# A change to a kernel

A Trainium2 kernel in raw Bass. Each change is traced through the code before it is run; then its result is given, and at the end why.

## The inputs

From the reference program:

~~~python
kernel_name = 'mk_lm_tower_d1_tok_ids256_r4_a6a9c9'
~~~

The reference program's inputs, by name, type and shape:

~~~text
x: int32 [4, 512]
L0_tok_emb_table: float32 [50257, 5, 64]
L0_attn_wq: float32 [1024, 64]
L0_attn_wkv: float32 [128, 64]
L0_attn_wo: float32 [64, 1024]
L0_attn_q_norm_w: float32 [64]
L0_attn_k_norm_w: float32 [64]
L0_ffn_sW1: float32 [64, 64]
L0_ffn_sb1: float32 [64]
L0_ffn_sW2: float32 [64, 128]
L0_ffn_sb2: float32 [128]
L0_ffn_sW3: float32 [128, 64]
L0_ffn_sb3: float32 [64]
L0_ffn_eW1: float32 [4, 64, 128]
L0_ffn_eb1: float32 [4, 128]
L0_ffn_eW2: float32 [4, 128, 64]
L0_ffn_eb2: float32 [4, 64]
L0_ffn_eW3: float32 [4, 64, 64]
L0_ffn_eb3: float32 [4, 64]
L0_ffn_gW: float32 [64, 4]
L0_ffn_gb: float32 [4]
~~~

## The kernel

This version passes the check below. Parts that the changes do not touch are left out, as marked.

~~~python
import concourse.bass as bass
import concourse.mybir as mybir
import numpy as np
from contextlib import ExitStack
FP32 = mybir.dt.float32
I32 = mybir.dt.int32
ALU = mybir.AluOpType
ACT = mybir.ActivationFunctionType
AX = mybir.AxisListType
B, S, D = 4, 512, 64
C = 5
H = 16
PAIRS = H // 2
P = 128
TILES = S // P
SLOTS = S // P
WIN = 2 * P
E, EH1, EH2, SH1, SH2 = 4, 128, 64, 64, 128
# ... lines 19 to 25 left out
EARLY, EARLY_W = _columns([("ident", P), ("trig", S), ("k_cos", TILES * D), ("k_sin", TILES * D),
                           ("swap_sign", D), ("qn", D), ("kn", D), ("ident2", D)])
LATE, LATE_W = _columns([("wo", PAIRS * D), ("eW2", E * EH2), ("sW3", D), ("eW3", 2 * P), ("eb1", E),
                         ("eb2", 2), ("sb2", 1), ("sb1", 1), ("eb3", E * D), ("sb3", D), ("before", E * E)])
W64, W64_W = _columns([("wq", H * D), ("wkv", 2 * D), ("sW1", SH1), ("eW1", E * EH1), ("sW2", SH2), ("gW", E)])
NORM = {what: i for i, what in enumerate([("x", 0), ("x", 1), ("x", 2), ("f", 0), ("x", 3), ("f", 1), ("f", 2),
                                          ("f", 3)])}
def build(nc, tok, table, early_d, late_d, w64_d, gb_d, out):
    with ExitStack() as ctx:
        def sb(name, shape, dt=FP32):
            return ctx.enter_context(nc.sbuf_tensor(name, shape, dt))
        def sem(name):
            return ctx.enter_context(nc.semaphore(name))
        idx = sb("idx", [P, B * SLOTS], I32)
        emb = sb("emb", [P, B, 2 * SLOTS, C * D])
        early = sb("early", [P, EARLY_W])
        late = sb("late", [P, LATE_W])
        w64 = sb("w64", [D + 1, W64_W])
        ones = sb("ones", [P, D])
        gs = sb("gs", [P, D])
# ... lines 46 to 50 left out
        stat = sb("stat", [P, 8, SLOTS])
        xT = sb("xT", [D, S])
        fxT = sb("fxT", [D + 1, S])
        kq = sb("kq", [P, 4, TILES, D])
        kstat = sb("kstat", [P, 5, TILES])
        ktok = sb("ktok", [P, TILES, 2, D])
        kst = [sb(f"kst{i}", [P, S]) for i in range(2)]
        v = [sb(f"v{i}", [P, TILES, D]) for i in range(2)]
        qsq = [sb(f"qsq{i}", [P, H, D]) for i in range(2)]
        qstat = [sb(f"qstat{i}", [P, 5, H]) for i in range(2)]
        qs = [sb(f"qs{i}", [P, TILES, H, 2, D]) for i in range(2)]
        qst = [sb(f"qst{i}", [P, S]) for i in range(4)]
        pT = [sb(f"pT{i}", [P, 2, 4 * WIN - P]) for i in range(2)]
        pS = [sb(f"pS{i}", [P, 2, TILES - 1, P]) for i in range(2)]
        oT = sb("oT", [P, PAIRS, S])
# ... lines 66 to 69 left out
        yT = reuse(0, 0, S)
# ... lines 71 to 73 left out
        gcmp = reuse(0, 4 * S, 3 * SLOTS * E * E).rearrange("p (i j e f) -> p i j e f", i=3, j=SLOTS, e=E)
        wb = reuse(1, 0, SLOTS * E * D).rearrange("p (j e d) -> p j e d", e=E, d=D)
        base = reuse(1, SLOTS * E * D, 5 * SLOTS * D).rearrange("p (i j d) -> p i j d", i=5, d=D)
        he1 = reuse(2, 0, E * S).rearrange("p (e s) -> p e s", s=S)
        fsum = reuse(2, E * S, 2 * SLOTS * D).rearrange("p (i j d) -> p i j d", i=2, d=D)
        eo2 = sb("eo2", [P, SLOTS, E, D])
        ge = sb("ge", [P, 8, SLOTS, E])
        gw = [sb(f"gw{i}", [P, SLOTS, E]) for i in range(2)]
        gst = sb("gst", [P, 6, SLOTS])
        bank = [ctx.enter_context(nc.psum_tensor(f"bank{i}", [P, 512], FP32)) for i in range(8)]
        QP0, QP1, QT, OP, DN = bank[0], bank[1], bank[2], bank[6], bank[7]
        SC = bank[3:5]
        def ffn_bank(f, stage):
            if f == B - 1:
# ... lines 88 to 95 stand in the diff
        def lc(name, rows=P):
            o, w = LATE[name]
            return late[0:rows, o:o + w]
        def wc(name, rows=D):
            o, w = W64[name]
            return w64[0:rows, o:o + w]
        ident = ec("ident")
        s_idx = sem("s_idx")
        s_halo0 = [sem(f"s_halo0_{b}") for b in range(B)]
        s_emb = [sem(f"s_emb{b}") for b in range(B)]
        s_halo = [sem(f"s_halo{b}") for b in range(B)]
        s_early = sem("s_early")
# ... lines 108 to 113 stand in the diff
        s_xT = sem("s_xT")
# ... lines 115 to 120 stand in the diff
        s_kst = sem("s_kst")
        s_q = sem("s_q")
        s_qsq = sem("s_qsq")
        s_qs = sem("s_qs")
        s_qd = sem("s_qd")
        s_qt = sem("s_qt")
        s_qst = sem("s_qst")
# ... lines 128 to 134 left out
        s_qsum = sem("s_qsum")
        s_oT = sem("s_oT")
        s_yTp = sem("s_yTp")
        s_yT = sem("s_yT")
        s_y = sem("s_y")
        s_h = sem("s_h")
# ... lines 141 to 143 left out
        s_f2r = sem("s_f2r")
# ... lines 145 to 153 left out
        s_l3 = sem("s_l3")
# ... lines 155 to 162 left out
        HALF_W = [2 * WIN, WIN + P]
        @block.sync
        def _(sp):
            sp.dma_start(idx[:, :], tok).then_inc(s_idx, 16)
# ... lines 167 to 177 stand in the diff
            sp.wait_ge(s_out, 16 * B)
        @block.gpsimd
        def _(pool):
            pool.memset(ones[:, :], 1.0).then_inc(s_ones, 1)
            pool.wait_ge(s_ones, 1)
            pool.memset(fxT[D:D + 1, :], 1.0).then_inc(s_ones, 1)
            pool.wait_ge(s_ones, 2)
# ... lines 185 to 191 left out
            def strided(first, step, count):
                return bass.AP(tensor=first.tensor, offset=first.offset,
                               ap=[first.ap[0], [step, count], first.ap[-1]])
            def mask(n):
                own = pT[n % 2][:, :, 0:(TILES - 1) * WIN].rearrange("p h (t w) -> p h t w", w=WIN)
                for hh in range(2):
                    pool.wait_ge(s_p, 4 * n + 2 * hh + 2)
                    blocks = strided(pT[n % 2][:, hh, 0:P], WIN, TILES)
                    pool.affine_select(out=blocks, in_=blocks, compare_op=ALU.is_ge, fill=0.0, base=0,
                                       pattern=[[0, TILES], [1, P]], channel_multiplier=-1).then_inc(s_m, 1)
                    pool.wait_ge(s_m, 4 * n + 2 * hh + 1)
                    blocks = own[:, hh, :, P:WIN]
                    pool.affine_select(out=blocks, in_=blocks, compare_op=ALU.is_ge, fill=0.0, base=0,
                                       pattern=[[0, TILES - 1], [-1, P]], channel_multiplier=1).then_inc(s_m, 1)
# ... lines 206 to 208 left out
                    nxt = strided(pT[n % 2][:, hh, WIN:WIN + P], WIN, TILES - 1)
                    pool.tensor_tensor(pS[n % 2][:, hh], nxt, own[:, hh, :, P:WIN], ALU.add).then_inc(s_ps, 1)
                    pool.wait_ge(s_ps, 2 * n + hh + 1)
            def base_steps(f, steps):
                weight = gw[f % 2][:, :, :].unsqueeze(3).broadcast_to([P, SLOTS, E, D])
                b3 = lc("eb3").rearrange("p (e d) -> p e d", d=D).unsqueeze(1).broadcast_to([P, SLOTS, E, D])
                sb3 = lc("sb3").unsqueeze(1).broadcast_to([P, SLOTS, D])
                for i in steps:
                    if i == 0:
                        pool.wait_ge(s_gwt, f + 1)
                        if f:
                            pool.wait_ge(s_fin, f)
                        pool.tensor_tensor(wb[:, :, :, :], weight, b3, ALU.mult).then_inc(s_base, 1)
                    else:
                        x, y = [(wb[:, :, 0, :], wb[:, :, 1, :]), (wb[:, :, 2, :], wb[:, :, 3, :]),
# ... lines 224 to 232 stand in the diff
                        base_steps(b - 2, range(1, 6))
            base_steps(B - 2, range(1, 6))
# ... lines 235 to 242 stand in the diff
                act.activation(xT[:, :].rearrange("d (p j) -> d p j", j=SLOTS), src, ACT.Copy).then_inc(s_xT, 1)
            def keep_fxT(f):
                act.wait_ge(s_xTp, NORM["f", f] + 1)
                if f == 0:
                    act.wait_ge(s_ones, 2)
                    act.wait_ge(s_late, 16)
                else:
                    act.wait_ge(s_f1, (E + 1) * f)
                act.activation(fxT[0:D, :], ffn_bank(f, "T")[0:D, :], ACT.Copy).then_inc(s_fxT, 1)
            def relu_first(f, i):
                act.wait_ge(s_f1, (E + 1) * f + i + 1)
# ... lines 254 to 259 left out
                act.activation(dst, ffn_bank(f, f"F{i}")[0:rows, :], ACT.Relu,
                               bias=lc("sb1", SH1) if i == 0 else lc("eb1")[:, i - 1:i]).then_inc(s_f1r, 1)
            def relu_second(f, i):
# ... lines 263 to 265 left out
                act.activation(hs2[:, :] if i == 0 else he2[:, i - 1, :], ffn_bank(f, f"S{i}")[:, :], ACT.Relu,
                               bias=lc("sb2") if i == 0 else lc("eb2")[:, i - 1:i]).then_inc(s_f2r, 1)
# ... lines 268 to 273 left out
            def ffn_middle(f, slot):
                if f >= 0:
                    if slot == 6:
                        relu_first(f, 1)
                    elif slot == 7:
                        relu_first(f, 4)
                        relu_second(f, 0)
            def ffn_end(f, slot):
                if f >= 0:
                    if slot == 4:
                        keep_fxT(f)
                    elif slot == 5:
                        relu_first(f, 0)
                        gate_exp(f)
                    elif slot == 6:
                        weight_exp(f)
                        relu_first(f, 2)
                        relu_first(f, 3)
# ... lines 292 to 308 stand in the diff
            roots = [0]
            def root(st):
                roots[0] += 1
                act.wait_ge(s_sum, roots[0])
                act.activation(st[:, 3, :], st[:, 1, :], ACT.Ln).then_inc(s_log, 1)
                act.wait_ge(s_log, roots[0])
                act.activation(st[:, 2, :], st[:, 3, :], ACT.Exp, scale=-0.5).then_inc(s_root, 1)
# ... lines 316 to 321 stand in the diff
                    if slot == 1:
                        root(kstat)
                    elif 3 <= slot <= 6:
                        root(qstat[(slot - 3) % 2])
            def end(b, slot):
                if b < B:
                    if slot == 0:
                        keep_xT(b)
                    elif slot == 6:
                        keep_kst(b)
                    if 3 <= slot <= 6:
                        copy_q(b, slot - 3)
                    if 2 <= slot <= 5:
                        square_q(b, slot - 2)
            def near_reciprocal(n):
                act.wait_ge(s_pv, n + 1)
                if n:
                    act.wait_ge(s_oT, n)
                act.activation(r0[:, :], DN[:, :], ACT.Ln).then_inc(s_ln, 1)
                act.wait_ge(s_ln, n + 1)
                act.activation(r0[:, :], r0[:, :], ACT.Exp, scale=-1.0).then_inc(s_r0, 1)
            def keep_yT(b):
# ... lines 344 to 362 stand in the diff
                for half in range(2):
                    u = 4 * n + 2 * hh + half
                    act.wait_ge(s_sc, u + 1)
                    w = HALF_W[half]
                    act.activation(pT[n % 2][:, hh, 2 * WIN * half:2 * WIN * half + w],
                                   SC[u % 2][:, 0:w], ACT.Exp, bias=shift[:, 1:2]).then_inc(s_p, 1)
            for b in range(B):
                for p in range(PAIRS):
                    n = b * PAIRS + p
# ... lines 372 to 377 stand in the diff
                    exps(n, 1)
                    inverse_roots(b + 1, p)
# ... lines 380 to 385 stand in the diff
            f = B - 1
            root(stat)
            keep_fxT(f)
            relu_first(f, 0)
# ... lines 390 to 399 left out
        def _(dve):
            links, roots = [0], [0]
            def link(ins):
                links[0] += 1
                ins.then_inc(s_dve, 1)
                dve.wait_ge(s_dve, links[0])
            def ask_root(ins):
                roots[0] += 1
                ins.then_inc(s_sum, 1)
                return roots[0]
            def spread(x, n):
                return x.unsqueeze(2).broadcast_to([P, x.shape[-1], n])
# ... lines 412 to 415 left out
            def deviation():
                link(dve.tensor_tensor(sq[:, :, :], xc[:, :, :], xc[:, :, :], ALU.mult))
                link(dve.reduce_sum(stat[:, 0, :], sq[:, :, :], AX.X))
                return ask_root(dve.tensor_scalar(stat[:, 1, :], stat[:, 0, :], D * LN_EPS, None, ALU.add))
            def refine(asked, st):
                dve.wait_ge(s_root, asked)
                link(dve.tensor_tensor(st[:, 0, :], st[:, 2, :], st[:, 2, :], ALU.mult))
                link(dve.tensor_tensor(st[:, 0, :], st[:, 0, :], st[:, 1, :], ALU.mult))
                link(dve.scalar_tensor_tensor(st[:, 4, :], st[:, 0, :], 3.0, st[:, 2, :], ALU.subtract, ALU.mult))
            def norm_scale(asked, n):
                refine(asked, stat)
                if n:
                    dve.wait_ge(s_xTp, n)
                dve.scalar_tensor_tensor(xn[:, :, :], xc[:, :, :], -0.5 * float(D) ** 0.5, spread(stat[:, 4, :], D),
                                         ALU.mult, ALU.mult).then_inc(s_xn, 1)
            def embed(b):
                dve.wait_ge(s_emb[b], 16 * SLOTS)
                dve.wait_ge(s_halo[b], 16)
                dve.wait_ge(s_halo0[b], 16)
                rows = emb[:, b, :, :].rearrange("p k c -> p (k c)")
                shifted = bass.AP(tensor=rows.tensor, offset=rows.offset,
                                  ap=[rows.ap[0], [C * D, SLOTS], [1, D], [C * D + D, C]])
                link(dve.reduce_sum(h[:, b, :, :], shifted, AX.X))
                centre(h[:, b, :, :])
                return deviation()
# ... lines 441 to 446 stand in the diff
                ins = dve.tensor_copy(kq[:, 0], kv[:, :, 0:D])
                ins.then_inc(s_kv_read, 1)
                dve.wait_ge(s_kv_read, 2 * b + 2)
# ... lines 450 to 493 stand in the diff
                    asked["x"] = embed(b + 1)
                if b < B:
                    if slot == 0:
                        norm_scale(asked["x"], NORM["x", b])
# ... lines 498 to 504 stand in the diff
            def gate_max(f):
                dve.wait_ge(s_g, f + 1)
                logits = ffn_bank(f, "G")[:, 0:SLOTS * E].rearrange("p (j e) -> p j e", e=E)
                ins = dve.tensor_copy(ge[:, 7], logits)
                ins.then_inc(s_gc, 1)
                dve.wait_ge(s_gc, f + 1)
                link(dve.reduce_max(gst[:, 0, :], ge[:, 7], AX.X))
                dve.tensor_tensor(ge[:, 0], ge[:, 7], spread(gst[:, 0, :], E), ALU.subtract).then_inc(s_gx, 1)
            def gate_probabilities(f):
                dve.wait_ge(s_ge, f + 1)
                link(dve.reduce_sum(gst[:, 1, :], ge[:, 1], AX.X))
                link(dve.reciprocal(gst[:, 4, :], gst[:, 1, :]))
                link(dve.tensor_tensor(ge[:, 2], ge[:, 1], spread(gst[:, 4, :], E), ALU.mult))
                link(dve.reduce_max(gst[:, 2, :], ge[:, 2], AX.X))
                dve.tensor_tensor(ge[:, 3], ge[:, 2], spread(gst[:, 2, :], E), ALU.subtract).then_inc(s_gp, 1)
                dve.wait_ge(s_gp, f + 1)
            def gate_ranks(f):
                if f == 0:
                    dve.wait_ge(s_late, 16)
                mine = ge[:, 2].unsqueeze(3).broadcast_to([P, SLOTS, E, E])
                other = ge[:, 2].unsqueeze(2).broadcast_to([P, SLOTS, E, E])
                link(dve.tensor_tensor(gcmp[:, 0], other, mine, ALU.is_gt))
# ... lines 527 to 532 left out
            def gate_weights(f):
# ... lines 534 to 539 left out
                dve.tensor_tensor(gw[f % 2][:, :, :], ge[:, 5], spread(gst[:, 5, :], E), ALU.mult).then_inc(s_gwt, 1)
                dve.wait_ge(s_gwt, f + 1)
            def weigh_experts(f):
                for i in range(2):
                    dve.wait_ge(s_f3, 3 * f + i + 1)
                    ins = dve.tensor_tensor(
# ... lines 546 to 548 left out
                    ins.then_inc(s_l3, 1)
                dve.wait_ge(s_l3, 3 * f + 2)
            def finish(f):
# ... lines 552 to 554 left out
                dve.tensor_tensor(fsum[:, 1], ffn_bank(f, "L0")[:, 0:SLOTS * D].rearrange("p (j d) -> p j d", d=D),
                                  base[:, 4], ALU.add).then_inc(s_l3, 1)
                dve.wait_ge(s_l3, 3 * f + 3)
                dve.tensor_tensor(h[:, f, :, :], fsum[:, 0], fsum[:, 1], ALU.add).then_inc(s_fin, 1)
# ... lines 559 to 573 left out
            def ffn_end(b, slot):
                f = b - 1 if slot >= 2 else b - 2
                if f >= 0:
                    if slot == 1:
                        finish(f)
                    elif slot == 2:
                        centre(h[:, f, :, :])
                    elif slot == 6:
                        gate_ranks(f)
            def rotate(n):
# ... lines 584 to 586 left out
                dve.tensor_tensor(qst[n % 4][:, :], QT[:, :], ec("trig"), ALU.mult).then_inc(s_qst, 1)
            def divide(n):
                dve.wait_ge(s_r0, n + 1)
                link(dve.tensor_tensor(nw[:, :], DN[:, :], r0[:, :], ALU.mult))
                link(dve.scalar_tensor_tensor(nw[:, :], nw[:, :], 2.0, r0[:, :], ALU.subtract, ALU.mult))
                b = n // PAIRS
                if b:
                    dve.wait_ge(s_yTp, b)
                dve.scalar_tensor_tensor(oT[:, n % PAIRS, :], OP[:, :], -1.0, nw[:, :],
# ... lines 596 to 603 stand in the diff
            link(dve.tensor_scalar(sq[:, 1, :], gs[:, :], -1.0, None, ALU.mult))
            link(dve.tensor_tensor(sq[:, 0, :], gs[:, :], sq[:, 1, :], ALU.max))
# ... lines 606 to 620 stand in the diff
                for p in range(PAIRS):
                    n = b * PAIRS + p
                    last_of_all = n == B * PAIRS - 1
                    if not last_of_all:
                        rotate(2 * n + 2)
                    if p == 2 and b:
                        add_y(b - 1)
# ... lines 628 to 637 stand in the diff
            f = B - 1
            weigh_experts(f - 1)
            divide(B * PAIRS - 1)
            finish(f - 1)
            add_y(f)
            dve.wait_ge(s_h, B)
            centre(h[:, f, :, :])
            norm_scale(deviation(), NORM["f", f])
# ... lines 646 to 652 left out
        def _(pe):
            def transpose_x(kind, b):
                n = NORM[kind, b]
                pe.wait_ge(s_xn, n + 1)
                if n == 0:
                    pe.wait_ge(s_early, 16)
                elif kind == "x":
                    pe.wait_ge(s_kst, b)
                    if b > 2:
                        pe.wait_ge(s_f2r, 3 * (b - 3) + 1)
                elif b:
                    pe.wait_ge(s_l3, 3 * b if b < B - 1 else 3 * b - 2)
                dst = QP0 if kind == "x" else ffn_bank(b, "T")
                for j in range(SLOTS):
                    last = pe.transpose(dst[0:D, j * P:(j + 1) * P], xn[:, j, :], ident)
                last.then_inc(s_xTp, 1)
            def project_kv(b):
                pe.wait_ge(s_xT, b + 1)
                pe.wait_ge(s_w64, 32)
                for t in range(TILES):
# ... lines 673 to 692 stand in the diff
            def end(b, slot):
                if b < B:
                    if slot == 0:
                        transpose_x("x", b)
                    elif 2 <= slot <= 5:
                        project_q(b, slot - 2)
                    elif slot == 6:
# ... lines 700 to 707 stand in the diff
                    src = qs[b % 2][:, t, head].rearrange("p a d -> p (a d)")
                    last = pe.transpose(QT[:, t * P:(t + 1) * P], src, ident)
                last.then_inc(s_qt, 1)
            def scores(n):
                if n % H == 0:
                    pe.wait_ge(s_kst, n // H + 1)
                pe.wait_ge(s_qst, n + 1)
                for half in range(2):
                    u = 2 * n + half
                    if u >= 2:
                        pe.wait_ge(s_p, u - 1)
                    bk = SC[u % 2]
                    for kt, c, w in HALVES[half]:
                        for odd in range(2):
                            o = D * odd
                            seen = slice(o, min(o + P + D, w))
                            last = pe.matmul(bk[o:o + D, c + seen.start:c + seen.stop],
                                             kst[n // H % 2][:, kt * P + o:kt * P + o + D],
                                             qst[n % 4][:, kt * P + seen.start:kt * P + seen.stop],
                                             start=True, stop=True, skip_group_check=True)
                    last.then_inc(s_sc, 1)
            def weigh(n):
                if n % PAIRS == 0:
                    pe.wait_ge(s_kv_read, 2 * (n // PAIRS) + 1)
                pe.wait_ge(s_m, 4 * n + 4)
                if n:
                    pe.wait_ge(s_oT, n)
                for t in range(TILES):
                    w = WIN if t < TILES - 1 else P
                    for hh in range(2):
                        pe.matmul(OP[D * hh:D * hh + D, t * P:t * P + w], v[n // PAIRS % 2][:, t, :],
                                  pT[n % 2][:, hh, t * WIN:t * WIN + w],
                                  start=(t == 0), stop=(t == TILES - 1), skip_group_check=True)
                for hh in range(2):
                    pe.matmul(DN[D * hh:D * hh + D, 0:P], ones[:, :], pT[n % 2][:, hh, 0:P], start=True, stop=False,
                              skip_group_check=True)
                pe.wait_ge(s_ps, 2 * n + 2)
                for hh in range(2):
                    last = pe.matmul(DN[D * hh:D * hh + D, P:S], ones[:, :],
# ... lines 747 to 770 stand in the diff
                for j in range(SLOTS):
                    last = pe.matmul(bk[:, j * E:(j + 1) * E], fxT[:, j * P:(j + 1) * P], wc("gW", D + 1),
                                     start=True, stop=True)
                last.then_inc(s_g, 1)
            def first(f, i):
                bk = ffn_bank(f, f"F{i}")
# ... lines 777 to 783 stand in the diff
                elif i == 2:
                    pe.wait_ge(s_l3, 3 * f)
                if i == 0:
                    last = pe.matmul(bk[0:SH1, :], wc("sW1"), fxT[0:D, :], start=True, stop=True)
                else:
                    last = pe.matmul(bk[:, :], wc("eW1")[:, (i - 1) * EH1:i * EH1], fxT[0:D, :], start=True, stop=True)
                last.then_inc(s_f1, 1)
            def second(f, i):
                bk = ffn_bank(f, f"S{i}")
                pe.wait_ge(s_f1r, (E + 1) * f + (1, 3, 5)[i])
                if f < B - 1 and i == 0:
                    pe.wait_ge(s_kst, min(f + 3, B))
                elif f < B - 1 and i == 1:
                    pe.wait_ge(s_f1r, (E + 1) * (f + 1))
                if f == B - 1 and i == 1:
                    pe.wait_ge(s_gc, B)
                if i == 0:
                    last = pe.matmul(bk[:, :], wc("sW2", SH1), hs1[:, :], start=True, stop=True)
                for k in range(2 if i else 0):
                    e = 2 * (i - 1) + k
                    last = pe.matmul(bk[D * k:D * k + D, :], lc("eW2")[:, e * EH2:(e + 1) * EH2],
                                     he1[:, e, :], start=True, stop=True)
                last.then_inc(s_f2, 1)
            def third(f, i):
                bk = ffn_bank(f, f"L{i}")
                pe.wait_ge(s_f2r, 3 * f + i + 1)
                if i == 0:
                    pe.wait_ge(s_l3, 3 * f + 1)
                for j in range(SLOTS):
                    if i == 0:
                        last = pe.matmul(bk[:, j * D:(j + 1) * D], hs2[:, j * P:(j + 1) * P], lc("sW3"),
                                         start=True, stop=True)
                    else:
                        last = pe.matmul(bk[:, j * P:(j + 1) * P], he2[:, i - 1, j * P:(j + 1) * P],
                                         lc("eW3")[:, (i - 1) * P:i * P], start=True, stop=True)
                last.then_inc(s_f3, 1)
            def ffn_middle(b, slot):
                f = b - 1 if slot >= 2 else b - 2
                if f >= 0:
# ... lines 823 to 825 left out
                    elif slot == 5:
                        gates(f)
                    elif slot == 6:
                        first(f, 1)
                    elif slot == 7:
                        first(f, 4)
                        second(f, 0)
            def ffn_end(b, slot):
                f = b - 1 if slot >= 2 else b - 2
                if f >= 0:
                    if slot == 0:
                        third(f, 0)
                    elif slot == 4:
                        transpose_x("f", f)
                    elif slot == 5:
                        first(f, 0)
                    elif slot == 6:
                        first(f, 2)
                        first(f, 3)
# ... lines 845 to 864 stand in the diff
                        output_T(b - 1)
                    ffn_middle(b, p)
                    scores(2 * n + 1)
                    if n + 1 < B * PAIRS:
# ... lines 869 to 874 stand in the diff
                    ffn_end(b, p)
# ... lines 876 to 886 stand in the diff
            first(f, 2)
            second(f, 0)
            first(f, 3)
# ... lines 890 to 895 left out
def _tables():
# ... lines 897 to 899 left out
    cos, sin = np.repeat(np.cos(theta), 2, 1), np.repeat(np.sin(theta), 2, 1)
    sign = np.tile(np.array([-1.0, 1.0], f32), D // 2)
    by_tile = lambda a: a.reshape(TILES, P, D).transpose(1, 0, 2).reshape(P, TILES * D)
    e = np.arange(E)
    return {
        "ident": np.eye(P, dtype=f32), "trig": np.concatenate([cos.T, sin.T], 0),
        "k_cos": by_tile(cos), "k_sin": by_tile(sin * sign),
        "swap_sign": np.tile(-sign, (P, 1)), "ident2": np.tile(np.eye(D, dtype=f32), (2, 1)),
        "before": np.tile((e[None, :] < e[:, None]).astype(f32).reshape(1, E * E), (P, 1)),
# ... lines 909 to 916 left out
def kernel(**inputs):
# ... lines 918 to 922 left out
    early = _pack(EARLY, EARLY_W, P, {**{k: t[k] for k in ("ident", "trig", "k_cos", "k_sin", "swap_sign", "ident2")},
# ... lines 924 to 927 left out
    late = _pack(LATE, LATE_W, P, {
# ... lines 929 to 933 left out
    w64 = _pack(W64, W64_W, D, {
# ... lines 935 to 949 left out
~~~

## The check

Each version is built for the chip and then run in the instruction-level simulator with its race detector on. The run must end, and the outputs must be finite and agree with the reference within bounds. A version can fail by a data race, a semaphore race, a deadlock, NaN or inf, wrong values, a read of memory that it has not written, or a refusal by the build. The simulator fills memory that was never written with NaN and refuses most reads of bytes that still belong to an earlier tile.

## Change 1, to the kernel above

~~~diff
--- before.py
+++ after.py
@@ -88,8 +88,14 @@
                 return bank[{"T": 0, "G": 2, "F0": 3, "F1": 4, "F2": 5, "F3": 6, "F4": 7,
                              "S0": 0, "S1": 2, "S2": 3, "L1": 4, "L2": 5, "L0": 6}[stage]]
             return {"F3": QP1, "S0": QP0, "S2": QP1, "L2": QP1}.get(stage, bank[5])
-        def q_banks(b, t):
-            return [(bank[0], bank[1]), (bank[3], bank[4]), (bank[5], bank[6]), (bank[7], bank[2])][t if b == 0 else 0]
+        def y_banks(b):
+            return (QT, QP0) if b == B - 1 else (QP1, QP1)
+        def unit(b, t, half):
+            return TILES * half + t if b == 0 else 2 * TILES * b + 2 * t + half
+        def q_bank(b, t, half):
+            if b == 0:
+                return bank[[3, 4, 5, 6][t] if half == 0 else [5, 1][t % 2]]
+            return (QP0, QP1)[half]
         def ec(name):
             o, w = EARLY[name]
             return early[:, o:o + w]
@@ -108,6 +114,7 @@
         s_late = sem("s_late")
         s_w64 = sem("s_w64")
         s_ones = sem("s_ones")
+        s_warm = sem("s_warm")
         s_shift = sem("s_shift")
         s_xn = sem("s_xn")
         s_xTp = sem("s_xTp")
@@ -115,6 +122,7 @@
         s_fxT = sem("s_fxT")
         s_kv = sem("s_kv")
         s_kv_read = sem("s_kv_read")
+        s_kn = sem("s_kn")
         s_krot = sem("s_krot")
         s_ktok = sem("s_ktok")
         s_kp = sem("s_kp")
@@ -167,11 +175,12 @@
             for b in range(B):
                 sp.dma_start(emb[P - 1:P, b, SLOTS:, :],
                              table[0:1, :].unsqueeze(1).broadcast_to([1, SLOTS, C * D])).then_inc(s_halo0[b], 16)
-            sp.dma_start(early[:, :], early_d).then_inc(s_early, 16)
-            sp.dma_start(w64[0:D, :], w64_d).then_inc(s_w64, 16)
-            for b in range(B):
                 sp.wait_ge(s_emb[b], 16 * SLOTS)
                 sp.dma_start(emb[0:P - 1, b, SLOTS:, :], emb[1:P, b, 0:SLOTS, :]).then_inc(s_halo[b], 16)
+                if b == 0:
+                    sp.dma_start(w64[0:D, :], w64_d).then_inc(s_w64, 16)
+                    sp.dma_start(w64[D:D + 1, W64["gW"][0]:W64["gW"][0] + E], gb_d).then_inc(s_w64, 16)
+            sp.dma_start(late[:, :], late_d).then_inc(s_late, 16)
             for b in range(B):
                 sp.wait_ge(s_fin, b + 1)
                 sp.dma_start(out[b].rearrange("(p j) d -> p j d", j=SLOTS), h[:, b, :, :]).then_inc(s_out, 16)
@@ -224,9 +233,35 @@
                                 (base[:, 0], base[:, 1]), (base[:, 2], sb3), (base[:, 3], h[:, f, :, :])][i - 1]
                         pool.tensor_tensor(base[:, i - 1], x, y, ALU.add).then_inc(s_base, 1)
                     pool.wait_ge(s_base, 6 * f + i + 1)
+            def key_stack(b):
+                pool.wait_ge(s_kn, b + 1)
+                if b:
+                    pool.wait_ge(s_kp, b)
+                steps = [5 * b]
+                def step(ins):
+                    steps[0] += 1
+                    ins.then_inc(s_krot, 1)
+                    pool.wait_ge(s_krot, steps[0])
+                cos = ec("k_cos").rearrange("p (t d) -> p t d", d=D)
+                sin = ec("k_sin").rearrange("p (t d) -> p t d", d=D)
+                step(pool.tensor_tensor(kq[:, 0], kq[:, 1], cos, ALU.mult))
+                for e in range(2):
+                    step(pool.tensor_tensor(kq[:, 2, :, e::2], kq[:, 1, :, 1 - e::2], sin[:, :, e::2], ALU.mult))
+                step(pool.tensor_tensor(kq[:, 3], kq[:, 0], kq[:, 2], ALU.add))
+                step(pool.tensor_tensor(ktok[:, :, 0, :], kq[:, 3], gs[:, :].unsqueeze(1).broadcast_to([P, TILES, D]),
+                                        ALU.mult))
+                sign = ec("swap_sign")
+                for e in range(2):
+                    pool.tensor_tensor(ktok[:, :, 1, e::2], ktok[:, :, 0, 1 - e::2],
+                                       sign[:, e::2].unsqueeze(1).broadcast_to([P, TILES, D // 2]),
+                                       ALU.mult).then_inc(s_ktok, 1)
+                    pool.wait_ge(s_ktok, 2 * b + e + 1)
+            key_stack(0)
             for b in range(B):
                 for p in range(PAIRS):
                     mask(b * PAIRS + p)
+                    if p == 2 and b + 1 < B:
+                        key_stack(b + 1)
                     if p == PAIRS - 1 and b:
                         base_steps(b - 1, range(0, 1))
                     elif p == 0 and b >= 2:
@@ -235,8 +270,7 @@
             base_steps(B - 1, range(0, 6))
         @block.scalar
         def _(act):
-            act.dma_start(w64[D:D + 1, W64["gW"][0]:W64["gW"][0] + E], gb_d).then_inc(s_w64, 16)
-            act.dma_start(late[:, :], late_d).then_inc(s_late, 16)
+            act.dma_start(early[:, :], early_d).then_inc(s_early, 16)
             def keep_xT(b):
                 act.wait_ge(s_xTp, NORM["x", b] + 1)
                 src = QP0[0:D, :].rearrange("d (j p) -> d p j", j=SLOTS)
@@ -292,17 +326,22 @@
                     elif slot == 7:
                         relu_second(f, 1)
                         relu_second(f, 2)
-            def square_q(b, t):
-                n = b * TILES + t
-                act.wait_ge(s_q, n + 1)
-                if n >= 2:
-                    act.wait_ge(s_qsum, n - 1)
-                for i, bk in enumerate(q_banks(b, t)):
-                    act.activation(qsq[t % 2][:, 8 * i:8 * i + 8, :], bk[:, :].rearrange("p (h d) -> p h d", d=D),
+            def square_q(b, t, halves=(0, 1)):
+                for i in halves:
+                    n = unit(b, t, i)
+                    act.wait_ge(s_q, n + 1)
+                    if b == 0 and t >= 2:
+                        act.wait_ge(s_qsum, n - 1)
+                    elif b:
+                        act.wait_ge(s_qsum, 2 * TILES * b if t < 2 else unit(b, t - 1, 0))
+                    act.activation(qsq[t % 2][:, 8 * i:8 * i + 8, :],
+                                   q_bank(b, t, i)[:, :].rearrange("p (h d) -> p h d", d=D),
                                    ACT.Square).then_inc(s_qsq, 1)
-            def copy_q(b, t):
-                act.wait_ge(s_qs, b * TILES + t + 1)
-                act.activation(qs[b % 2][:, t, :, 1, :], qs[b % 2][:, t, :, 0, :], ACT.Copy).then_inc(s_qd, 1)
+            def copy_q(b, t, halves=(0, 1)):
+                act.wait_ge(s_qs, unit(b, t, halves[-1]) + 1)
+                heads = slice(8 * halves[0], 8 * halves[-1] + 8)
+                act.activation(qs[b % 2][:, t, heads, 1, :], qs[b % 2][:, t, heads, 0, :],
+                               ACT.Copy).then_inc(s_qd, len(halves))
             def keep_kst(b):
                 act.wait_ge(s_kp, b + 1)
                 act.activation(kst[b % 2][:, :], QP0[:, :], ACT.Copy).then_inc(s_kst, 1)
@@ -316,6 +355,11 @@
             def inverse_roots(b, slot):
                 if slot == 3 and b >= 2:
                     root(stat)
+                if b == 1 and slot == 0:
+                    for t in range(TILES):
+                        if t >= 2:
+                            square_q(0, t, (1,))
+                        root(qstat[t % 2][:, :, 8:16])
                 if slot == 7 and b + 1 < B:
                     root(stat)
                 if b < B:
@@ -344,19 +388,19 @@
                 act.wait_ge(s_yTp, b + 1)
                 if b > 1:
                     act.wait_ge(s_f2, 3 * (b - 2) + 1)
-                act.activation(yT[:, :], QP1[:, :], ACT.Copy).then_inc(s_yT, 1)
+                act.activation(yT[:, :], y_banks(b)[0][:, :], ACT.Copy).then_inc(s_yT, 1)
             root(stat)
             keep_xT(0)
+            root(stat)
             root(kstat)
-            root(stat)
-            square_q(0, 0)
+            square_q(0, 0, (0,))
             for t in range(TILES):
                 if t + 1 < TILES:
-                    square_q(0, t + 1)
-                root(qstat[t % 2])
+                    square_q(0, t + 1, (0,))
+                root(qstat[t % 2][:, :, 0:8])
                 if t:
-                    copy_q(0, t - 1)
-            copy_q(0, TILES - 1)
+                    copy_q(0, t - 1, (0,))
+            copy_q(0, TILES - 1, (0,))
             keep_kst(0)
             act.wait_ge(s_shift, 1)
             def exps(n, hh):
@@ -372,6 +416,9 @@
                     if n >= 2:
                         act.wait_ge(s_pv, n - 1)
                     exps(n, 0)
+                    if n == 0:
+                        square_q(0, 0, (1,))
+                        square_q(0, 1, (1,))
                     if p == 1 and b:
                         keep_yT(b - 1)
                     ffn_middle(b - 1, p)
@@ -380,6 +427,9 @@
                     if n:
                         near_reciprocal(n - 1)
                     end(b + 1, p)
+                    if n == 0:
+                        for t in range(TILES):
+                            copy_q(0, t, (1,))
                     ffn_end(b - 1, p)
             near_reciprocal(B * PAIRS - 1)
             keep_yT(B - 1)
@@ -441,6 +491,8 @@
             def key_sums(b):
                 dve.wait_ge(s_kv, b + 1)
                 kv = QP0[:, :].rearrange("p (t c) -> p t c", c=2 * D)
+                if b:
+                    dve.wait_ge(s_ktok, 2 * b)
                 if b >= 2:
                     dve.wait_ge(s_pv, (b - 1) * PAIRS)
                 dve.tensor_copy(v[b % 2][:, :, :], kv[:, :, D:2 * D]).then_inc(s_kv_read, 1)
@@ -450,44 +502,28 @@
                 link(dve.tensor_tensor(kq[:, 1], kq[:, 0], kq[:, 0], ALU.mult))
                 link(dve.reduce_sum(kstat[:, 0, :], kq[:, 1], AX.X))
                 return ask_root(dve.tensor_scalar(kstat[:, 1, :], kstat[:, 0, :], D * RMS_EPS, None, ALU.add))
-            def key_stack(asked, b):
+            def key_norm(asked, b):
                 refine(asked, kstat)
-                if b:
-                    dve.wait_ge(s_kp, b)
-                link(dve.scalar_tensor_tensor(kq[:, 1], kq[:, 0], -0.5, spread(kstat[:, 4, :], D),
-                                              ALU.mult, ALU.mult))
-                cos = ec("k_cos").rearrange("p (t d) -> p t d", d=D)
-                sin = ec("k_sin").rearrange("p (t d) -> p t d", d=D)
-                dve.tensor_tensor(kq[:, 0], kq[:, 1], cos, ALU.mult).then_inc(s_krot, 1)
-                for e in range(2):
-                    dve.tensor_tensor(kq[:, 2, :, e::2], kq[:, 1, :, 1 - e::2], sin[:, :, e::2],
-                                      ALU.mult).then_inc(s_krot, 1)
-                dve.wait_ge(s_krot, 3 * b + 3)
-                link(dve.tensor_tensor(kq[:, 3], kq[:, 0], kq[:, 2], ALU.add))
-                link(dve.tensor_tensor(ktok[:, :, 0, :], kq[:, 3], gs[:, :].unsqueeze(1).broadcast_to([P, TILES, D]),
-                                       ALU.mult))
-                sign = ec("swap_sign")
-                for e in range(2):
-                    dve.tensor_tensor(ktok[:, :, 1, e::2], ktok[:, :, 0, 1 - e::2],
-                                      sign[:, e::2].unsqueeze(1).broadcast_to([P, TILES, D // 2]),
-                                      ALU.mult).then_inc(s_ktok, 1)
-            def query_sums(b, t):
-                n = b * TILES + t
-                q = qstat[t % 2]
-                dve.wait_ge(s_qsq, 2 * n + 2)
-                ins = dve.reduce_sum(q[:, 0, :], qsq[t % 2][:, :, :], AX.X)
-                ins.then_inc(s_qsum, 1)
+                dve.scalar_tensor_tensor(kq[:, 1], kq[:, 0], -0.5, spread(kstat[:, 4, :], D),
+                                         ALU.mult, ALU.mult).then_inc(s_kn, 1)
+            def query_sums(b, t, halves=(0, 1)):
+                n = unit(b, t, halves[-1])
+                heads = slice(8 * halves[0], 8 * halves[-1] + 8)
+                q = qstat[t % 2][:, :, heads]
+                dve.wait_ge(s_qsq, n + 1)
+                ins = dve.reduce_sum(q[:, 0, :], qsq[t % 2][:, heads, :], AX.X)
+                ins.then_inc(s_qsum, len(halves))
                 dve.wait_ge(s_qsum, n + 1)
                 return ask_root(dve.tensor_scalar(q[:, 1, :], q[:, 0, :], D * RMS_EPS, None, ALU.add))
-            def query_scale(asked, b, t):
-                refine(asked, qstat[t % 2])
+            def query_scale(asked, b, t, halves=(0, 1)):
+                refine(asked, qstat[t % 2][:, :, 8 * halves[0]:8 * halves[-1] + 8])
                 if b >= 2:
                     dve.wait_ge(s_qt, (b - 1) * H)
-                for i, bk in enumerate(q_banks(b, t)):
-                    ins = dve.scalar_tensor_tensor(qs[b % 2][:, t, 8 * i:8 * i + 8, 0, :],
-                                                   bk[:, :].rearrange("p (h d) -> p h d", d=D), -0.5,
-                                                   spread(qstat[t % 2][:, 4, 8 * i:8 * i + 8], D), ALU.mult, ALU.mult)
-                ins.then_inc(s_qs, 1)
+                for i in halves:
+                    dve.scalar_tensor_tensor(qs[b % 2][:, t, 8 * i:8 * i + 8, 0, :],
+                                             q_bank(b, t, i)[:, :].rearrange("p (h d) -> p h d", d=D), -0.5,
+                                             spread(qstat[t % 2][:, 4, 8 * i:8 * i + 8], D),
+                                             ALU.mult, ALU.mult).then_inc(s_qs, 1)
             asked = {}
             def middle(b, slot):
                 if slot == 7 and b + 1 < B:
@@ -498,7 +534,7 @@
                     elif slot == 1:
                         asked["k"] = key_sums(b)
                     elif slot == 2:
-                        key_stack(asked["k"], b)
+                        key_norm(asked["k"], b)
                     elif 3 <= slot <= 6:
                         query_scale(query_sums(b, slot - 3), b, slot - 3)
             before = lc("before").rearrange("p (e f) -> p e f", f=E)
@@ -596,8 +632,10 @@
                                          ALU.mult, ALU.mult).then_inc(s_oT, 1)
             def add_y(b):
                 dve.wait_ge(s_y, b + 1)
-                dve.tensor_tensor(h[:, b, :, :], h[:, b, :, :], QP1[:, 0:SLOTS * D].rearrange("p (j d) -> p j d", d=D),
-                                  ALU.add).then_inc(s_h, 1)
+                dve.tensor_tensor(h[:, b, :, :], h[:, b, :, :],
+                                  y_banks(b)[1][:, 0:SLOTS * D].rearrange("p (j d) -> p j d", d=D), ALU.add).then_inc(s_h, 1)
+            dve.memset(qst[3][:, :], 1.0).then_inc(s_warm, 1)
+            norm_scale(embed(0), 0)
             dve.wait_ge(s_early, 16)
             link(dve.tensor_tensor(gs[:, :], ec("qn"), ec("kn"), ALU.mult))
             link(dve.tensor_scalar(gs[:, :], gs[:, :], float(D) ** 0.5, None, ALU.mult))
@@ -606,15 +644,14 @@
             link(dve.reduce_max(shift[:, 0:1], sq[:, 0, :], AX.X))
             link(dve.tensor_scalar(shift[:, 1:2], shift[:, 0:1], -1.0, 80.0, ALU.mult, ALU.add))
             dve.tensor_scalar(shift[:, 1:2], shift[:, 1:2], 0.0, None, ALU.min).then_inc(s_shift, 1)
-            norm_scale(embed(0), 0)
+            asked["x"] = embed(1)
             key_root = key_sums(0)
-            asked["x"] = embed(1)
-            sums = {0: query_sums(0, 0)}
-            key_stack(key_root, 0)
+            sums = {0: query_sums(0, 0, (0,))}
+            key_norm(key_root, 0)
             for t in range(TILES):
                 if t + 1 < TILES:
-                    sums[t + 1] = query_sums(0, t + 1)
-                query_scale(sums[t], 0, t)
+                    sums[t + 1] = query_sums(0, t + 1, (0,))
+                query_scale(sums[t], 0, t, (0,))
             rotate(0)
             rotate(1)
             for b in range(B):
@@ -628,10 +665,17 @@
                     if p >= 3:
                         ffn_middle(b, p)
                     middle(b + 1, p)
+                    if n == 0:
+                        sums = [query_sums(0, t, (1,)) for t in range(2)]
                     if p == 0:
                         ffn_middle(b, p)
                     if not last_of_all:
                         rotate(2 * n + 3)
+                    if n == 0:
+                        for t in range(TILES):
+                            query_scale(sums[t], 0, t, (1,))
+                            if t + 2 < TILES:
+                                sums.append(query_sums(0, t + 2, (1,)))
                     if n:
                         divide(n - 1)
                     ffn_end(b, p)
@@ -673,20 +717,24 @@
                     last = pe.matmul(QP0[:, t * 2 * D:(t + 1) * 2 * D], xT[0:D, t * P:(t + 1) * P], wc("wkv"),
                                      start=True, stop=True)
                 last.then_inc(s_kv, 1)
-            def project_q(b, t):
-                if t == 0:
+            def project_q(b, t, halves=(0, 1)):
+                if b and t == 0:
                     pe.wait_ge(s_kv_read, 2 * b + 2)
                     if b >= 2:
                         pe.wait_ge(s_h, b - 1)
-                elif b:
-                    pe.wait_ge(s_qs, b * TILES + t)
-                for i, bk in enumerate(q_banks(b, t)):
-                    last = pe.matmul(bk[:, :], xT[0:D, t * P:(t + 1) * P], wc("wq")[:, 512 * i:512 * i + 512],
-                                     start=True, stop=True)
-                last.then_inc(s_q, 1)
+                for i in halves:
+                    if b:
+                        pe.wait_ge(s_qs, unit(b, t, 0))
+                    elif i == 1 and t != 1:
+                        pe.wait_ge(s_qs, {0: 3, 2: 5, 3: 6}[t])
+                    pe.matmul(q_bank(b, t, i)[:, :], xT[0:D, t * P:(t + 1) * P], wc("wq")[:, 512 * i:512 * i + 512],
+                              start=True, stop=True).then_inc(s_q, 1)
             def transpose_k(b):
                 pe.wait_ge(s_ktok, 2 * b + 2)
-                pe.wait_ge(s_qs, (b + 1) * TILES)
+                if b:
+                    pe.wait_ge(s_qs, 2 * TILES * (b + 1))
+                else:
+                    pe.wait_ge(s_kv_read, 2)
                 for t in range(TILES):
                     last = pe.transpose(QP0[:, t * P:(t + 1) * P], ktok[:, t].rearrange("p a d -> p (a d)"), ident)
                 last.then_inc(s_kp, 1)
@@ -700,8 +748,10 @@
                         transpose_k(b)
             def transpose_q(n):
                 b, head = n // H, n % H
-                if head == 0:
-                    pe.wait_ge(s_qd, (b + 1) * TILES)
+                if n == 0:
+                    pe.wait_ge(s_qd, TILES)
+                elif n == H // 2 or head == 0:
+                    pe.wait_ge(s_qd, 2 * TILES * (b + 1))
                 if n:
                     pe.wait_ge(s_qst, n)
                 for t in range(TILES):
@@ -747,24 +797,37 @@
                                      pS[n % 2][:, hh].rearrange("p t w -> p (t w)"), start=False, stop=True,
                                      skip_group_check=True)
                 last.then_inc(s_pv, 1)
-            def output_T(b):
+            def output_T(b, quads=range(PAIRS // 2)):
                 if b == 0:
                     pe.wait_ge(s_late, 16)
-                pe.wait_ge(s_oT, (b + 1) * PAIRS)
-                if b:
-                    pe.wait_ge(s_l3, 3 * b - 1)
-                for q in range(PAIRS // 2):
+                if b < B - 1:
+                    pe.wait_ge(s_oT, (b + 1) * PAIRS)
+                    if b:
+                        pe.wait_ge(s_l3, 3 * b - 1)
+                else:
+                    pe.wait_ge(s_qst, B * H)
+                bk = y_banks(b)[0]
+                for q in quads:
+                    if b == B - 1:
+                        pe.wait_ge(s_oT, b * PAIRS + 2 * q + 2)
                     for odd in range(2):
                         p = 2 * q + odd
-                        last = pe.matmul(QP1[D * odd:D * odd + D, :], lc("wo")[:, p * D:(p + 1) * D], oT[:, p, :],
+                        last = pe.matmul(bk[D * odd:D * odd + D, :], lc("wo")[:, p * D:(p + 1) * D], oT[:, p, :],
                                          start=(q == 0), stop=(q == PAIRS // 2 - 1), skip_group_check=True)
-                last.then_inc(s_yTp, 1)
+                if q == PAIRS // 2 - 1:
+                    last.then_inc(s_yTp, 1)
             def output(b):
                 pe.wait_ge(s_yT, b + 1)
+                if b == B - 1:
+                    pe.wait_ge(s_f2r, 3 * b - 2)
                 yv = yT[:, :].rearrange("d (p j) -> d j p", j=SLOTS)
                 for j in range(SLOTS):
-                    last = pe.matmul(QP1[:, j * D:(j + 1) * D], yv[:, j, :], ec("ident2"), start=True, stop=True)
+                    last = pe.matmul(y_banks(b)[1][:, j * D:(j + 1) * D], yv[:, j, :], ec("ident2"),
+                                     start=True, stop=True)
                 last.then_inc(s_y, 1)
+            def keep_warm(bk, data, count):
+                for _ in range(count):
+                    pe.matmul(bk[0:D, :], ones[:, :], data, start=True, stop=True)
             def gates(f):
                 pe.wait_ge(s_fxT, f + 1)
                 bk = ffn_bank(f, "G")
@@ -777,7 +840,7 @@
                 if f < B - 1 and i == 0:
                     pe.wait_ge(s_gc, f + 1)
                 elif f < B - 1 and i == 3:
-                    pe.wait_ge(s_qs, min(f + 3, B) * TILES)
+                    pe.wait_ge(s_qs, min(f + 3, B) * 2 * TILES)
                     pe.wait_ge(s_h, f + 1)
                 elif f < B - 1:
                     pe.wait_ge(s_f1r, (E + 1) * f + min(i, 3))
@@ -845,20 +908,26 @@
                     elif slot == 7:
                         second(f, 1)
                         second(f, 2)
+            pe.wait_ge(s_ones, 2)
+            pe.wait_ge(s_warm, 1)
+            keep_warm(DN, qst[3][:, :], 16)
             transpose_x("x", 0)
             project_kv(0)
             for t in range(TILES):
-                project_q(0, t)
+                project_q(0, t, (0,))
+            keep_warm(DN, qst[3][:, :], 2)
             transpose_k(0)
             transpose_q(0)
             transpose_q(1)
-            pe.wait_ge(s_ones, 2)
             for b in range(B):
                 for p in range(PAIRS):
                     n = b * PAIRS + p
                     scores(2 * n)
                     if n + 1 < B * PAIRS:
                         transpose_q(2 * n + 2)
+                    if n == 0:
+                        project_q(0, 0, (1,))
+                        project_q(0, 1, (1,))
                     if p == 1 and b + 1 < B:
                         project_kv(b + 1)
                     if p == 1 and b:
@@ -869,6 +938,9 @@
                         transpose_q(2 * n + 3)
                     if n:
                         weigh(n - 1)
+                    else:
+                        project_q(0, 2, (1,))
+                        project_q(0, 3, (1,))
                     end(b + 1, p)
                     if p == 1 and b:
                         output(b - 1)
@@ -876,11 +948,17 @@
             f = B - 1
             third(f - 1, 1)
             third(f - 1, 2)
+            output_T(f, range(PAIRS // 2 - 1))
             weigh(B * PAIRS - 1)
             third(f - 1, 0)
-            output_T(f)
+            spare = SC[0]
+            keep_warm(spare, ec("trig"), 3)
+            output_T(f, range(PAIRS // 2 - 1, PAIRS // 2))
+            keep_warm(spare, ec("trig"), 1)
             output(f)
+            keep_warm(spare, ec("trig"), 5)
             transpose_x("f", f)
+            keep_warm(spare, ec("trig"), 1)
             gates(f)
             first(f, 0)
             first(f, 1)
~~~

### Trace

1. Inventory.
- Banks: `y_banks` gives QT/QP0 for b=3, QP1 otherwise. `q_bank(0)` gives banks 3,4,5,6 for half 0 and 5,1,5,1 for half 1; b>=1 gives QP0/QP1. `unit` numbers half tiles.
- Semaphores: `s_warm` and `s_kn` are new; `s_krot` and `s_ktok` move to gpsimd.
- DMAs: w64, gb and late go to sync, early goes to scalar, and halo DMAs interleave by b.
- gpsimd: `key_stack` over kq, gs, ktok and early.
- scalar: halved `square_q`/`copy_q`/roots, and `keep_yT` reads `y_banks`.
- vector: `key_norm`, halved sums/scale, memset of qst[3], `embed(1)` before `key_sums(0)`.
- tensor: halved projections, split `output_T`, `output` in QP0 for b=3, `keep_warm` into DN and SC[0].

2. DMAs. Sync issues halo0[b], waits `s_emb[b]`, then issues halo[b]. Vector waits both semaphores and `s_emb[b]`. Both w64 transfers run once, at b=0, reaching the 32 that `project_kv` needs. Late precedes the `s_fin` waits, so readers behind `s_late` are not stuck. Early gives 16, awaited by vector and by `transpose_x` for n=0. Closed.

3. Does the root order match at startup? Vector asks: embed(0)=1, embed(1)=2, key_sums(0)=3, half-0 query sums 4..7. Scalar runs root(stat), keep_xT, root(stat), root(kstat), then four qstat roots on 0:8. The order matches. embed(1) rewrites xc after norm_scale read it. The vector queue is strict FIFO by the Trainium skill's PSUM page, and several `link` waits on later instructions stand between. stat rows read by refine 1 are linked. Closed.

4. Half 0 of b=0. The units are 0..3, so `s_q` reaches 4. Scalar squares tile 2 after `s_qsum`>=1 and tile 3 after >=2; both write a qsq half already summed. Vector asks for tile t+1 before scaling tile t, so scalar's roots always have a request. Tile 2 writes qstat[0] only after tile 0's refine. `copy_q` waits 1..4 and gives `s_qd`=4. `transpose_q(0)` and heads 1..7 read only heads 0..7, hence 4 suffices.

5. Is QP0 free for `transpose_k(0)` without the query wait? Batch 0's q tiles no longer use QP0. Its last readers are the two copies of `key_sums(0)`, which yield `s_kv_read`=2. The line `pe.wait_ge(s_kv_read, 2)` covers both. QT receives no q tile now.

6. Half 1 of b=0. Tile 0 goes to bank 5, whose earlier holder is half 0 of tile 2: wait `s_qs`>=3 is exact. Tile 1 takes bank 1, unused so far. Tile 2 reuses bank 5 held by unit 4: wait 5. Tile 3 reuses bank 1 held by unit 5: wait 6. Exact.
Scalar squares units 4 and 5 after exps(0,0), disjoint from half 0 in qsq. Units 6 and 7 wait `s_qsum` 5 and 6.
Vector asks 8 and 9, runs rotate(3), scales tile 0, asks 10, scales tile 1, asks 11. Scalar does root 8, root 9, square 2, root 10, square 3, root 11.

7. Could step 6 deadlock? rotate(3) needs transpose_q(3), behind scores(1), which needs `s_p`>=2 from exps(0,0), ahead of the squares. Square of tile 2 needs project_q(0,2), which needs scale of tile 0, which needs root 8; scalar has already issued that. Tensor then reaches transpose_x("x",1), whose `s_xn`=2 comes from middle(1,0) before the new sums. keep_xT(1) overwrites xT only after that transpose; matmuls complete in program order, so the projections have read xT. copy_q then reaches `s_qd`=8, awaited at n=8. No cycle.

8. Later batches. For b=1 the units are 8..15. project_q(1,0) waits `s_qs`>=8 and `s_kv_read`>=4; tile 1 waits 10; transpose_k waits 16. square_q waits `s_qsum` 8 for t<2, then unit(1,1,0)=10 for tile 2, which is tile 0's two counts. `copy_q` adds 2 per tile, so `s_qd` is 8(b+1). For b=3: 24..31, final wait 32. `first(f,3)` is scaled likewise.

9. Is an increment of 2 on compute legal? `then_inc(s_qsum, len(halves))` and `then_inc(s_qd, len(halves))` give 2. The Trainium skill's overview says compute semaphores go by 1, without saying that a builder refuses 2. All waits use totals and each semaphore has one incrementing engine, so ordering is sound. Whether 2 builds is not settled by printed lines; a residual risk remains.

10. `key_stack` on gpsimd. `s_kn` follows vector's `s_early` wait and the linked gs. Five steps per b match `steps=[5*b]`, each waited, which handles unsynchronised Q7 cores; operands are SBUF only. key_sums(b) waits `s_ktok`>=2b before rewriting kq. `s_kp`>=b guards ktok against the previous transposes. At p=2 gpsimd waits for key_norm(b+1), reached by vector after rotate and root(kstat), neither needing the next mask. transpose_k is at p=6. Closed.

11. Warm-up. It reads ones (`s_ones` 2) and qst[3] (`s_warm` 1) and writes DN[0:64]. rotate(3) rewrites qst[3] after a transpose queued behind both warm-up groups; its wait lines are left out, but vector reads QT only for a transpose counted in `s_qt`. DN is next written by weigh(0), with start=True in every quadrant.
exps reads whole SC banks, though scores leaves corners unwritten. Banks 3 and 4 were filled in full by half 0 of tiles 0 and 1, so the corners are written; affine_select zeroes their exponentials.

12. Tail, b=3. output_T quads 0..2 wait `s_qst`=64, freeing QT, and `s_oT` 26, 28, 30. All come from divides not needing weigh(31). divide(31) waits `s_yTp`>=3, not 4, so no cycle. Quad 3 waits 32 and continues with start False; warm matmuls between write bank 3, not QT, leaving its written-bits intact.
Could scalar still read SC[0]? weigh(31) waited `s_m`=128, which implies `s_p`=128: all exps done.

13. output(3) writes QP0. Its last holder is S0 of f=2, read by relu_second(2,0); `s_f2r`>=3*3-2=7 is that count. transpose_x("f",3) then writes bank 0, after `s_xn`=8, which follows add_y's read. gates(3) writes bank 2 after keep_yT read it, by `s_yT`=4. first(3,0) overwrites warm data in bank 3 in tensor order.

14. Weighing. No wait came out short and no cycle was found. The riskiest new access is the write of QP0 by output(3), closed by `pe.wait_ge(s_f2r, 3 * b - 2)`; next is bank 5 reuse, closed by `{0: 3, 2: 5, 3: 6}`. Remaining doubt is the increment of 2 and left-out lines. The forecast is a pass.

Verdict before the run: it passes the check (chance of passing: 82 in 100).

### Result

The version passed the check.

## Why change 1 passed

A near version failed with a data race:

~~~text
RaceCondition: Single-core race (core 0)
READ(xT) without proper synchronization with prior op WRITE(xT) which is Activation instruction #38, but this READ is only synchronized with Activation instructions through #35.
Prior Instruction I-837 : ACT Activation wait:S[s_xTp]>=2 out=[dt.float32@xT_set:[[512, 64], [1, 512]]] in=[dt.float32@bank0_set:[[512, 64], [1, 128], [128, 4]], 0, 1, 0] func=ActivationFunctionType.Copy  update:S[s_xT]++1
[cut]
~~~

From that version to this one (the hunks that bear on the fault; 4 others are left out):

~~~diff
--- before.py
+++ after.py
@@ -923,7 +926,7 @@
                     if n + 1 < B * PAIRS:
                         transpose_q(2 * n + 2)
-                    if n < 2:
-                        project_q(0, 2 * n, (1,))
-                        project_q(0, 2 * n + 1, (1,))
+                    if n == 0:
+                        project_q(0, 0, (1,))
+                        project_q(0, 1, (1,))
                     if p == 1 and b + 1 < B:
                         project_kv(b + 1)
@@ -936,4 +939,7 @@
                     if n:
                         weigh(n - 1)
+                    else:
+                        project_q(0, 2, (1,))
+                        project_q(0, 3, (1,))
                     end(b + 1, p)
                     if p == 1 and b:
~~~

The place that could most easily have broken is the last use of batch 0's `xT`. `keep_xT(1)` overwrites it once `s_xTp` reaches 2, and that count comes from `transpose_x("x", 1)`, which `end(b + 1, p)` issues at n=0. Here the `else:` branch puts `project_q(0, 2, (1,))` and `project_q(0, 3, (1,))` before that call. All four deferred projections therefore precede the transpose. The Trainium skill's PSUM page says MATMULs start and complete in program order, so `s_xTp`>=2 implies that their reads of `xT` are over.

In the near version `if n < 2:` issued tiles 2 and 3 at n=1, after that transpose. The message's prior write waits `s_xTp>=2`, reads bank0 and increments `s_xT`: it is `keep_xT(1)`. The unsynchronised read is likely `project_q(0, 2, (1,))`, which stood before `project_kv(1)` and its `pe.wait_ge(s_xT, b + 1)`. Waiting for that write would not have helped, since batch 0's columns would already be replaced.

The deciding rule is that every reader of the old buffer must precede the event that releases its overwrite. It comes from the code; the message shows only the missing order between such a read and the overwrite. The four other hunks between the two versions are not printed, so what they move cannot be checked here.

The trace in hindsight. Step 7 decided it: "keep_xT(1) overwrites xT only after that transpose; matmuls complete in program order". Step 6's recounted bank waits of 3, 5 and 6 hold as well.

Step 11 is false in "exps reads whole SC banks": half 0 reads 512 columns, but half 1 reads WIN + P = 384. The conclusion stands, because banks 3 and 4 were both filled over 512 columns. That step's mask argument leans on the left-out `HALVES`, and its qst[3] argument on partly hidden `rotate` lines.

The result settles step 9's doubt for this build and simulator: increments of 2 on `s_qsum` and `s_qd` are accepted. Their behaviour on a chip is not run.

To carry over. When projections are deferred past the start of the next batch, check that each still precedes the instruction whose semaphore releases the overwrite of their input, as well as checking the banks they write.
